# A change to a kernel

A Trainium2 kernel in raw Bass. Each change is traced through the code before it is run; then its result is given, and at the end why.

## The inputs

From the reference program:

~~~python
kernel_name = 'mk_adj_preln_d1_adj_r2_3db841'
_drawn_inputs = setup_inputs
def setup_inputs(seed: int=0):
    np.random.seed(seed)
    _w = jnp.asarray
    def _rec_inputs():
        import jax
        import jax.numpy as jnp
        _gk = jax.random.key(seed)
        x = -0.001547 + 1.001 * jax.random.normal(jax.random.fold_in(_gk, 1), (512, 128), jnp.float32)
        _a = jax.random.bernoulli(jax.random.fold_in(_gk, 2), 0.00390625, (512, 512))
        _a = jnp.logical_or(_a, jnp.swapaxes(_a, -1, -2))
        _a = jnp.logical_or(_a, jnp.eye(512, dtype=bool))
        adj = _a.astype(jnp.int32)
        return (x, adj)
    x, adj = _rec_inputs()
    def _L0_gnn_setup():
        import jax, jax.numpy as jnp
        import numpy as np
        BT, BN, D, H = (512, 512, 128, 8)
        DH = D // H
        key = jax.random.key(seed)
        ks = jax.random.split(key, 16)
        s = 1.0 / np.sqrt(D)
        return {'h_target': jax.random.normal(ks[0], (BT, D), jnp.float32), 'h_neigh': jax.random.normal(ks[1], (BN, D), jnp.float32), 'adjacency': jax.random.randint(ks[2], (BT, BN), 0, 2, jnp.int32), 'edge_types': jax.random.randint(ks[3], (BT, BN), 0, 2, jnp.int32), 'Wq': jax.random.normal(ks[4], (D, D), jnp.float32) * s, 'bq': jnp.zeros((D,), jnp.float32), 'Wk': jax.random.normal(ks[5], (D, D), jnp.float32) * s, 'bk': jnp.zeros((D,), jnp.float32), 'Wv': jax.random.normal(ks[6], (D, D), jnp.float32) * s, 'bv': jnp.zeros((D,), jnp.float32), 'Wo': jax.random.normal(ks[7], (D, D), jnp.float32) * s, 'bo': jnp.zeros((D,), jnp.float32), 'E': jax.random.normal(ks[8], (2, D), jnp.float32)}
    _L0_gnn_all = _L0_gnn_setup()
    _L0_gnn_in = {k: v for k, v in _L0_gnn_all.items() if k in ('h_neigh', 'Wq', 'bq', 'Wk', 'bk', 'Wv', 'bv', 'Wo', 'bo', 'E')}
    del _L0_gnn_all
    return {'x': x, 'adj': adj, 'L0_gnn_h_neigh': _L0_gnn_in['h_neigh'], 'L0_gnn_Wq': _L0_gnn_in['Wq'], 'L0_gnn_bq': _L0_gnn_in['bq'], 'L0_gnn_Wk': _L0_gnn_in['Wk'], 'L0_gnn_bk': _L0_gnn_in['bk'], 'L0_gnn_Wv': _L0_gnn_in['Wv'], 'L0_gnn_bv': _L0_gnn_in['bv'], 'L0_gnn_Wo': _L0_gnn_in['Wo'], 'L0_gnn_bo': _L0_gnn_in['bo'], 'L0_gnn_E': _L0_gnn_in['E']}
def setup_inputs(seed=0):
    import zlib
    import numpy as np
    out = dict(_drawn_inputs(seed))
    spreads = {'L0_gnn_bq': (0.0, 0.368),
     'L0_gnn_bk': (0.0, 0.8),
     'L0_gnn_bv': (0.0, 0.1),
     'L0_gnn_bo': (0.0, 0.1)}
    factors = {}
    for name, (base, spread) in spreads.items():
        noise = np.random.default_rng([zlib.crc32(name.encode()), seed]).standard_normal(out[name].shape)
        drawn = base * np.exp(spread * noise) if base else spread * noise
        out[name] = jnp.asarray(drawn.astype(out[name].dtype))
    for name, factor in factors.items():
        out[name] = (out[name] * factor).astype(out[name].dtype)
    return out
~~~

## The kernel

This version passes the check below.

~~~python
from contextlib import ExitStack
import concourse.bass as bass
from concourse import mybir
B, N, D, H = 512, 512, 128, 8
DH = D // H
P = 128
BT, NT = B // P, N // P
PARTS = 3
Q_SLOTS = (0, 1, 2, 0, 1, 0)
K_SLOTS = (2, 1, 0, 1, 0, 0)
Q_PLACES = (0, 1, 2)
K_PLACES = (2, 1, 0)
SLOT_RUNS = ((0, 3), (3, 2), (5, 1))
PICKED = 2
PAIR_ROWS = DH * len(Q_SLOTS)
MAX_ROWS = 2
STACK = PAIR_ROWS + MAX_ROWS
G = 2
HG = H // G
CT = P // HG
MASKED = -(2.0**30)
FLOOR = -(2.0**29)
TINY = 1e-30
EPS = 1e-5
A_BANKS = (0, 1, 7)
A_AHEAD = 8
B_BANKS = (2, 3, 4)
ACC_BANK, MAX_BANK, MISC_BANK = 5, 6, 7
PV_AT = H * NT - A_AHEAD
K_BANKS, Q_BANKS, HT_BANK, WARM_BANK, V_BANK = (0, 1), (2, 5), 3, 6, 7
PICK_BANKS = {"k": (4, 6), "q": (1, 3)}
POOL_TILE = 2
PIECES = ((0, 2), (2, BT - 2))
HALVES = 2
HB = B // HALVES
TAIL_ACC, TAIL_SUMS, TAIL_SPREAD, TAIL_OUT = (5, 0), (7, 6), (1, 2), (3, 4)
WARM_UP = 9
KEEP_WARM = 1
DVE_MASKED = H * NT - A_AHEAD
def gnn_kernel(nc, x_in, adj_b, adj_n, pack_k, pack_w, bias_rows, out):
    f32, bf16, i32 = mybir.dt.float32, mybir.dt.bfloat16, mybir.dt.int32
    ACT = mybir.ActivationFunctionType
    ALU = mybir.AluOpType
    ctx = ExitStack()
    with ctx:
        def sb(name, shape, dt=f32):
            return ctx.enter_context(nc.sbuf_tensor(name, shape, dt))
        def sem(name):
            return ctx.enter_context(nc.semaphore(name))
        part_dram = {
            "q": nc.dram_tensor("q_parts_dram", (PARTS, D, B), bf16, kind="Internal").ap(),
            "k": nc.dram_tensor("k_parts_dram", (PARTS, D, N), bf16, kind="Internal").ap(),
        }
        xt = sb("xt", [P, BT, D])
        xn = sb("xn", [P, BT, D])
        stats = sb("stats", [P, BT, 6])
        mean_var = sb("mean_var", [P, BT, 2])
        std = sb("std", [P, BT])
        rstd = sb("rstd", [P, BT])
        eps = sb("eps", [P, 1])
        warm = sb("warm", [P, 1])
        warm2 = sb("warm2", [P, 1])
        hT = sb("hT", [P, B])
        pk = sb("pk", [P, N + D + 4])
        hnT, wkT = pk[:, 0:N], pk[:, N:N + D]
        bq_col, bk_col, e1_col = (pk[:, N + D + i:N + D + i + 1] for i in range(3))
        pw = sb("pw", [P, 4 * D])
        wqT, wvT = pw[:, 0:D], pw[:, D:2 * D]
        brow = sb("brow", [P, 2 * D])
        bv_row, bo_row = brow[:, 0:D], brow[:, D:2 * D]
        msgT = sb("msgT", [P, N])
        parts = {"q": sb("q_parts", [P, PARTS, B], bf16), "k": sb("k_parts", [P, PARTS, N], bf16)}
        QS = sb("QS", [P, H, B], bf16)
        KS = sb("KS", [P, H, N], bf16)
        adj_b_sb = sb("adj_b_sb", [P, BT * N], i32)
        adj_n_sb = sb("adj_n_sb", [P, NT * B], i32)
        mask_b = sb("mask_b", [P, BT, N], bf16)
        mask_n = sb("mask_n", [P, NT, B], bf16)
        V = sb("V", [P, NT, H, CT])
        masked_scores = sb("masked_scores", [P, len(A_BANKS), N], bf16)
        masked_n = sb("masked_n", [P, H * NT - DVE_MASKED, B])
        row_max = sb("row_max", [P, H, BT])
        max_parts = sb("max_parts", [P, H, BT, MAX_ROWS], bf16)
        prob = sb("prob", [P, H, NT, B])
        ident = sb("ident", [P, P])
        ident16 = sb("ident16", [P, P], bf16)
        minus16 = sb("minus16", [P, P], bf16)
        warm_up = sb("warm_up", [P, 512], bf16)
        pick = {"q": sb("q_pick", [P, PARTS, PICKED, PAIR_ROWS], bf16),
                "k": sb("k_pick", [P, PARTS, PICKED, PAIR_ROWS], bf16)}
        pick_sum = sb("pick_sum", [P, HG])
        U = sb("U", [P, G, B])
        recip = sb("recip", [P, G, BT * HG])
        tiny = sb("tiny", [P, 1])
        ctxT = sb("ctxT", [P, G, B])
        resid = sb("resid", [P, BT, D])
        y = sb("y", [P, BT, D])
        ps = ctx.enter_context(nc.psum_tensor("ps", [P, 8, 512], f32))
        x_loaded, pk_loaded, pw_loaded, rows_loaded = (
            sem("x_loaded"), sem("pk_loaded"), sem("pw_loaded"), sem("rows_loaded"))
        adj_b_loaded, adj_n_loaded = sem("adj_b_loaded"), sem("adj_n_loaded")
        part_written = {"q": sem("q_part_written"), "k": sem("k_part_written")}
        stacked = {"q": sem("q_stacked"), "k": sem("k_stacked")}
        stored = [sem(f"stored{i}") for i in range(HALVES)]
        eps_set, idents_zero, idents_ready, pick_ready, ones_ready = (
            sem("eps_set"), sem("idents_zero"), sem("idents_ready"), sem("pick_ready"), sem("ones_ready"))
        msg_ready, stats_ready, mean_ready, std_ready, rstd_ready, xn_ready = (
            sem("msg_ready"), sem("stats_ready"), sem("mean_ready"), sem("std_ready"), sem("rstd_ready"),
            sem("xn_ready"))
        xT_ready, hT_ready = sem("xT_ready"), sem("hT_ready")
        projected = {"q": sem("q_projected"), "k": sem("k_projected")}
        part_ready = {"q": sem("q_part_ready"), "k": sem("k_part_ready")}
        part_taken = {"q": sem("q_part_taken"), "k": sem("k_part_taken")}
        half_ready = {"q": sem("q_half_ready"), "k": sem("k_half_ready")}
        half_taken = {"q": sem("q_half_taken"), "k": sem("k_half_taken")}
        picked = {"q": sem("q_picked"), "k": sem("k_picked")}
        pick_placed = {"q": sem("q_pick_placed"), "k": sem("k_pick_placed")}
        warm_set, picks_zero, picks_set = sem("warm_set"), sem("picks_zero"), sem("picks_set")
        v_projected, v_ready = sem("v_projected"), sem("v_ready")
        mask_b_ready, mask_n_ready, mask_b_pool_ready, mask_n_pool_ready = (
            sem("mask_b_ready"), sem("mask_n_ready"), sem("mask_b_pool_ready"), sem("mask_n_pool_ready"))
        masked_ready = sem("masked_ready")
        scores_b, max_found, high_ready, max_split, max_turned, max_placed = (
            sem("scores_b"), sem("max_found"), sem("high_ready"), sem("max_split"), sem("max_turned"),
            sem("max_placed"))
        scores_n, exp_done, pv_done, u_ready = sem("scores_n"), sem("exp_done"), sem("pv_done"), sem("u_ready")
        sums_turned, tiny_ready, recip_ready, recip_spread, ctx_ready = (
            sem("sums_turned"), sem("tiny_ready"), sem("recip_ready"), sem("recip_spread"), sem("ctx_ready"))
        out_projected, resid_ready, y_ready = sem("out_projected"), sem("resid_ready"), sem("y_ready")
        block = ctx.enter_context(nc.Block())
        @block.sync
        def _(sp):
            sp.dma_start(xt[:, :, :], x_in).then_inc(x_loaded, 16)
            sp.dma_start(pw[:, :], pack_w).then_inc(pw_loaded, 16)
            for name in ("k", "q"):
                sp.wait_ge(part_ready[name], PARTS)
                sp.wait_ge(half_ready[name], PARTS)
                sp.dma_start(part_dram[name].rearrange("s f b -> f s b"), parts[name][:, :, :]).then_inc(
                    part_written[name], 16)
            for name, stack, slots, places in (("k", KS, K_SLOTS, K_PLACES), ("q", QS, Q_SLOTS, Q_PLACES)):
                sp.wait_ge(part_written[name], 16)
                rows = part_dram[name].rearrange("s (d h) b -> (s d) h b", h=H)
                for slot, length in SLOT_RUNS:
                    place = places[slots[slot]]
                    sp.dma_start(stack[DH * slot:DH * (slot + length), PICKED:H, :],
                                 rows[DH * place:DH * (place + length), PICKED:H, :]).then_inc(stacked[name], 16)
            sp.wait_ge(y_ready, 1)
            sp.dma_start(out[:, 0:PIECES[0][1] * D], y[:, 0:PIECES[0][1], :]).then_inc(stored[0], 16)
            sp.wait_ge(stored[0], 16)
        @block.gpsimd
        def _(pool):
            nc.gpsimd.memset(eps[:, :], EPS).then_inc(eps_set, 1)
            nc.gpsimd.memset(ident[:, :], 0.0)
            nc.gpsimd.memset(ident16[:, :], 0.0)
            nc.gpsimd.memset(minus16[:, :], 0.0)
            nc.gpsimd.memset(pick_sum[:, :], 0.0).then_inc(idents_zero, 1)
            pool.wait_ge(idents_zero, 1)
            for m, value in ((ident16, 1.0), (ident, 1.0), (minus16, -1.0)):
                nc.gpsimd.affine_select(out=m[:, :], in_=m[:, :], compare_op=ALU.not_equal, fill=value, base=0,
                                        pattern=[[-1, P]], channel_multiplier=1).then_inc(idents_ready, 1)
            nc.gpsimd.affine_select(out=pick_sum[:, :], in_=pick_sum[:, :], compare_op=ALU.not_equal, fill=1.0,
                                    base=-DH, pattern=[[-CT, HG]], channel_multiplier=1).then_inc(pick_ready, 1)
            nc.gpsimd.memset(V[:, :, :, :], 1.0).then_inc(ones_ready, 1)
            nc.gpsimd.memset(tiny[:, :], TINY).then_inc(tiny_ready, 1)
            pool.wait_ge(tiny_ready, 1)
            for j in range(HG):
                nc.gpsimd.memset(tiny[j * CT:j * CT + DH, :], 0.0).then_inc(tiny_ready, 1)
            pool.wait_ge(ones_ready, 1)
            nc.gpsimd.memset(KS[PAIR_ROWS:STACK, :, :], 1.0).then_inc(ones_ready, 1)
            pool.wait_ge(ones_ready, 2)
            pool.wait_ge(x_loaded, 16)
            pool.wait_ge(rows_loaded, 16)
            nc.gpsimd.tensor_tensor(resid[:, :, :], xt[:, :, :],
                                    bo_row.rearrange("p (t c) -> p t c", t=1).to_broadcast([P, BT, D]),
                                    ALU.add).then_inc(resid_ready, 1)
            pool.wait_ge(adj_b_loaded, 16)
            pool.wait_ge(resid_ready, 1)
            for t in range(POOL_TILE, BT):
                nc.gpsimd.tensor_scalar(mask_b[:, t, :], adj_b_sb[:, t * N:(t + 1) * N], 0.0, MASKED,
                                        ALU.is_equal, ALU.mult).then_inc(mask_b_pool_ready, 1)
            pool.wait_ge(adj_n_loaded, 16)
            for t in range(POOL_TILE, NT):
                nc.gpsimd.tensor_scalar(mask_n[:, t, :], adj_n_sb[:, t * B:(t + 1) * B], 0.0, MASKED,
                                        ALU.is_equal, ALU.mult).then_inc(mask_n_pool_ready, 1)
            for h in range(H):
                pool.wait_ge(max_found, (h + 1) * BT)
                nc.gpsimd.tensor_copy(max_parts[:, h, :, 0], row_max[:, h, :]).then_inc(high_ready, 1)
                pool.wait_ge(high_ready, h + 1)
                nc.gpsimd.tensor_tensor(max_parts[:, h, :, 1], row_max[:, h, :], max_parts[:, h, :, 0],
                                        ALU.subtract).then_inc(max_split, 1)
        @block.scalar
        def _(act):
            act.dma_start(pk[:, :], pack_k).then_inc(pk_loaded, 16)
            act.dma_start(brow[:, :], bias_rows.to_broadcast([P, 2 * D])).then_inc(rows_loaded, 16)
            act.dma_start(adj_b_sb[:, :], adj_b).then_inc(adj_b_loaded, 16)
            act.dma_start(adj_n_sb[:, :], adj_n).then_inc(adj_n_loaded, 16)
            act.wait_ge(eps_set, 1)
            nc.scalar.activation(warm[:, :], eps[:, :], ACT.Sqrt)
            def take_part(name, bank, bias, place, n):
                if n == 0:
                    act.wait_ge(projected[name], 1)
                else:
                    act.wait_ge(part_taken[name], n)
                nc.scalar.activation(parts[name][:, place, 0:HB], ps[:, bank, 0:HB], ACT.Identity,
                                     bias=bias).then_inc(part_ready[name], 1)
            def place_stack(name, stack, h):
                act.wait_ge(picked[name], h + 1)
                nc.scalar.activation(stack[0:PAIR_ROWS, h, :], ps[0:PAIR_ROWS, PICK_BANKS[name][h], :],
                                     ACT.Copy).then_inc(pick_placed[name], 1)
            act.wait_ge(mean_ready, 1)
            nc.scalar.activation(std[:, :], mean_var[:, :, 1], ACT.Sqrt, bias=eps[:, :]).then_inc(std_ready, 1)
            for n in range(PARTS):
                take_part("k", K_BANKS[0], bk_col, K_PLACES[n], n)
            for n in range(PARTS):
                take_part("q", Q_BANKS[0], bq_col, Q_PLACES[n], n)
                if n == 0:
                    place_stack("k", KS, 0)
            place_stack("q", QS, 0)
            place_stack("q", QS, 1)
            nc.scalar.activation(warm2[:, :], eps[:, :], ACT.Exp)
            def place_max(h):
                act.wait_ge(max_turned, h + 1)
                nc.scalar.activation(QS[PAIR_ROWS:STACK, h, :], ps[PAIR_ROWS:STACK, MAX_BANK, :],
                                     ACT.Copy).then_inc(max_placed, 1)
            place_max(0)
            for h in range(H):
                for t in range(NT):
                    k = h * NT + t
                    if k == PV_AT + NT - 1:
                        act.wait_ge(pv_done, 1)
                        act.wait_ge(tiny_ready, 1 + HG)
                        nc.scalar.activation(U[:, 0, :], ps[:, ACC_BANK, :], ACT.Identity,
                                             bias=tiny[:, :]).then_inc(u_ready, 1)
                    if k < DVE_MASKED:
                        act.wait_ge(scores_n, k + 1)
                        scores = ps[:, B_BANKS[k % len(B_BANKS)], :]
                    else:
                        act.wait_ge(masked_ready, k + 1 - DVE_MASKED)
                        scores = masked_n[:, k - DVE_MASKED, :]
                    nc.scalar.activation(prob[:, h, t, :], scores, ACT.Exp, scale=DH ** -0.5).then_inc(exp_done, 1)
                    if t == 1 and h + 1 < H:
                        place_max(h + 1)
            for i, (first, tiles) in enumerate(PIECES):
                act.wait_ge(pv_done, 2 + i)
                nc.scalar.activation(U[:, 1, first * P:(first + tiles) * P], ps[:, TAIL_ACC[i], 0:tiles * P],
                                     ACT.Identity, bias=tiny[:, :]).then_inc(u_ready, 1)
            act.wait_ge(y_ready, 2)
            act.dma_start(out[:, PIECES[1][0] * D:BT * D], y[:, PIECES[1][0]:BT, :]).then_inc(stored[1], 16)
            act.wait_ge(stored[1], 16)
        @block.vector
        def _(dve):
            nc.vector.memset(warm_up[:, :], 1.0).then_inc(warm_set, 1)
            nc.vector.memset(pick["q"][:, :, :, :], 0.0).then_inc(picks_zero, 1)
            nc.vector.memset(pick["k"][:, :, :, :], 0.0).then_inc(picks_zero, 1)
            dve.wait_ge(picks_zero, 2)
            dve.wait_ge(idents_ready, 1)
            by_head = ident16[:, :].rearrange("p (d h) -> p h d", h=H)
            for name, slots in (("q", Q_SLOTS), ("k", K_SLOTS)):
                for slot in range(len(slots)):
                    last = nc.vector.tensor_copy(
                        pick[name][:, slots[slot], :, DH * slot:DH * (slot + 1)], by_head[:, 0:PICKED, :])
            last.then_inc(picks_set, 1)
            dve.wait_ge(x_loaded, 16)
            for t in range(BT):
                last = nc.vector.bn_stats(stats[:, t, :], xt[:, t, :])
            last.then_inc(stats_ready, 1)
            dve.wait_ge(stats_ready, 1)
            for t in range(BT):
                last = nc.vector.bn_aggr(mean_var[:, t, :], stats[:, t, :])
            last.then_inc(mean_ready, 1)
            dve.wait_ge(pk_loaded, 16)
            nc.vector.tensor_scalar(msgT[:, :], hnT, e1_col, None, ALU.add).then_inc(msg_ready, 1)
            dve.wait_ge(std_ready, 1)
            nc.vector.reciprocal(rstd[:, :], std[:, :]).then_inc(rstd_ready, 1)
            dve.wait_ge(mean_ready, 1)
            dve.wait_ge(rstd_ready, 1)
            for t in range(BT):
                nc.vector.tensor_scalar(xn[:, t, :], xt[:, t, :], mean_var[:, t, 0:1], rstd[:, t:t + 1],
                                        ALU.subtract, ALU.mult).then_inc(xn_ready, 1)
            def take_part(name, bank, bias, place, n):
                if n == 0:
                    dve.wait_ge(projected[name], 2)
                else:
                    dve.wait_ge(half_taken[name], n)
                nc.vector.tensor_scalar(parts[name][:, place, HB:B], ps[:, bank, 0:HB], bias, None,
                                        ALU.add).then_inc(half_ready[name], 1)
            def place_v(t):
                nc.vector.tensor_tensor(
                    V[:, t, :, 0:DH], ps[:, V_BANK, t * D:(t + 1) * D].rearrange("p (h d) -> p h d", h=H),
                    bv_row.rearrange("p (h d) -> p h d", h=H), ALU.add).then_inc(v_ready, 1)
            take_part("k", K_BANKS[1], bk_col, K_PLACES[0], 0)
            dve.wait_ge(xT_ready, 1)
            nc.vector.tensor_scalar(hT[:, :], ps[:, HT_BANK, :], 0.0, None, ALU.max).then_inc(hT_ready, 1)
            take_part("k", K_BANKS[1], bk_col, K_PLACES[1], 1)
            dve.wait_ge(adj_b_loaded, 16)
            nc.vector.tensor_scalar(mask_b[:, 0:POOL_TILE, :],
                                    adj_b_sb[:, 0:POOL_TILE * N].rearrange("p (t n) -> p t n", n=N), 0.0, MASKED,
                                    ALU.is_equal, ALU.mult).then_inc(mask_b_ready, 1)
            take_part("k", K_BANKS[1], bk_col, K_PLACES[2], 2)
            dve.wait_ge(v_projected, 2)
            dve.wait_ge(ones_ready, 1)
            dve.wait_ge(rows_loaded, 16)
            for n in range(PARTS):
                take_part("q", Q_BANKS[1], bq_col, Q_PLACES[n], n)
                place_v(n)
            place_v(NT - 1)
            dve.wait_ge(picked["k"], PICKED)
            nc.vector.tensor_copy(KS[0:PAIR_ROWS, 1, :], ps[0:PAIR_ROWS, PICK_BANKS["k"][1], :]).then_inc(
                pick_placed["k"], 1)
            dve.wait_ge(adj_n_loaded, 16)
            nc.vector.tensor_scalar(mask_n[:, 0:POOL_TILE, :],
                                    adj_n_sb[:, 0:POOL_TILE * B].rearrange("p (t b) -> p t b", b=B), 0.0,
                                    MASKED, ALU.is_equal, ALU.mult).then_inc(mask_n_ready, 1)
            dve.wait_ge(mask_b_ready, 1)
            for h in range(H):
                for t in range(BT):
                    k = h * BT + t
                    if h == 0 and t >= POOL_TILE:
                        dve.wait_ge(mask_b_pool_ready, t + 1 - POOL_TILE)
                    dve.wait_ge(scores_b, k + 1)
                    nc.vector.tensor_tensor_reduce(
                        out=masked_scores[:, k % len(A_BANKS), :], in0=ps[:, A_BANKS[k % len(A_BANKS)], :], in1=mask_b[:, t, :],
                        scale=1.0, scalar=FLOOR, op0=ALU.add, op1=ALU.max,
                        accum_out=row_max[:, h, t:t + 1]).then_inc(max_found, 1)
            def invert_sums(step, bank, g, first, tiles):
                at = slice(first * HG, (first + tiles) * HG)
                dve.wait_ge(sums_turned, step + 1)
                nc.vector.reciprocal(recip[:, g, at], ps[:, bank, at]).then_inc(recip_ready, 1)
            def normalise(step, bank, g, first, tiles):
                at = slice(first * P, (first + tiles) * P)
                dve.wait_ge(recip_spread, step + 1)
                nc.vector.tensor_tensor(ctxT[:, g, at], ps[:, bank, at], U[:, g, at], ALU.mult).then_inc(ctx_ready, 1)
            def mask_scores(k):
                dve.wait_ge(scores_n, k + 1)
                nc.vector.tensor_tensor(masked_n[:, k - DVE_MASKED, :], ps[:, B_BANKS[k % len(B_BANKS)], :],
                                        mask_n[:, k % NT, :], ALU.add).then_inc(masked_ready, 1)
            for k in range(DVE_MASKED, H * NT - 1):
                mask_scores(k)
            invert_sums(0, MISC_BANK, 0, 0, BT)
            mask_scores(H * NT - 1)
            normalise(0, MISC_BANK, 0, 0, BT)
            invert_sums(1, TAIL_SUMS[0], 1, *PIECES[0])
            def finish(i):
                tiles = slice(PIECES[i][0], sum(PIECES[i]))
                dve.wait_ge(resid_ready, 1)
                dve.wait_ge(out_projected, 1 + i)
                nc.vector.tensor_tensor(y[:, tiles, :],
                                        ps[:, TAIL_OUT[i], :].rearrange("p (t c) -> p t c", t=BT)[:, tiles, :],
                                        resid[:, tiles, :], ALU.add).then_inc(y_ready, 1)
            normalise(1, TAIL_SPREAD[0], 1, *PIECES[0])
            invert_sums(2, TAIL_SUMS[1], 1, *PIECES[1])
            normalise(2, TAIL_SPREAD[1], 1, *PIECES[1])
            finish(0)
            finish(1)
        @block.tensor
        def _(pe):
            pe.wait_ge(warm_set, 1)
            for _ in range(WARM_UP):
                nc.tensor.matmul(ps[:, WARM_BANK, :], warm_up[:, 0:P], warm_up[:, :], start=True, stop=True)
            pe.wait_ge(idents_ready, 3)
            def take_away(name, banks, place, n):
                for i, ready, taken in ((0, part_ready, part_taken), (1, half_ready, half_taken)):
                    pe.wait_ge(ready[name], n + 1)
                    nc.tensor.matmul(ps[:, banks[i], 0:HB], minus16[:, :],
                                     parts[name][:, place, i * HB:(i + 1) * HB], start=False, stop=n == PARTS - 2,
                                     skip_group_check=True).then_inc(taken[name], 1)
            def project(name, banks, weights, operand):
                for i in range(HALVES):
                    nc.tensor.matmul(ps[:, banks[i], 0:HB], weights, operand[:, i * HB:(i + 1) * HB], start=True,
                                     stop=False, skip_group_check=True).then_inc(projected[name], 1)
            def pick_heads(name, places, h, n):
                last = nc.tensor.matmul(ps[0:PAIR_ROWS, PICK_BANKS[name][h], :], pick[name][:, n, h, :],
                                        parts[name][:, places[n], :], start=n == 0, stop=n == PARTS - 1)
                if n == PARTS - 1:
                    last.then_inc(picked[name], 1)
            pe.wait_ge(msg_ready, 1)
            project("k", K_BANKS, wkT, msgT)
            for t in range(BT):
                pe.wait_ge(xn_ready, t + 1)
                last = nc.tensor.transpose(ps[:, HT_BANK, t * P:(t + 1) * P], xn[:, t, :], ident[:, :])
            last.then_inc(xT_ready, 1)
            pe.wait_ge(pw_loaded, 16)
            def project_v(tiles):
                for t in tiles:
                    last = nc.tensor.matmul(ps[:, V_BANK, t * D:(t + 1) * D], msgT[:, t * P:(t + 1) * P], wvT,
                                            start=True, stop=True)
                last.then_inc(v_projected, 1)
            project_v((0, 1))
            take_away("k", K_BANKS, K_PLACES[0], 0)
            project_v((2, 3))
            pe.wait_ge(hT_ready, 1)
            project("q", Q_BANKS, wqT, hT)
            take_away("k", K_BANKS, K_PLACES[1], 1)
            pe.wait_ge(picks_set, 1)
            pe.wait_ge(part_ready["k"], PARTS)
            pe.wait_ge(half_ready["k"], PARTS)
            for n in range(PARTS):
                pick_heads("k", K_PLACES, 0, n)
            take_away("q", Q_BANKS, Q_PLACES[0], 0)
            for n in range(PARTS):
                pick_heads("k", K_PLACES, 1, n)
            take_away("q", Q_BANKS, Q_PLACES[1], 1)
            pe.wait_ge(part_ready["q"], PARTS)
            pe.wait_ge(half_ready["q"], PARTS)
            for h in range(PICKED):
                for n in range(PARTS):
                    pick_heads("q", Q_PLACES, h, n)
            def score_by_target(h, t):
                k = h * BT + t
                if A_BANKS[k % len(A_BANKS)] == V_BANK:
                    pe.wait_ge(v_ready, NT)
                if k >= len(A_BANKS):
                    pe.wait_ge(max_found, k + 1 - len(A_BANKS))
                nc.tensor.matmul(ps[:, A_BANKS[k % len(A_BANKS)], :], QS[0:PAIR_ROWS, h, t * P:(t + 1) * P],
                                 KS[0:PAIR_ROWS, h, :], start=True, stop=True).then_inc(scores_b, 1)
            def turn_max(h):
                pe.wait_ge(max_split, h + 1)
                if h >= 1:
                    pe.wait_ge(max_placed, h)
                for t in range(BT):
                    last = nc.tensor.matmul(ps[PAIR_ROWS:STACK, MAX_BANK, t * P:(t + 1) * P], max_parts[:, h, t, :],
                                            minus16[:, :], start=True, stop=True)
                last.then_inc(max_turned, 1)
            def score_by_neighbour(h, t):
                k = h * NT + t
                bank = ps[:, B_BANKS[k % len(B_BANKS)], :]
                before = k - len(B_BANKS)
                if before >= DVE_MASKED:
                    pe.wait_ge(masked_ready, before + 1 - DVE_MASKED)
                elif before >= 0:
                    pe.wait_ge(exp_done, before + 1)
                if k < DVE_MASKED:
                    if k == 0:
                        pe.wait_ge(mask_n_ready, 1)
                    if POOL_TILE <= k < NT:
                        pe.wait_ge(mask_n_pool_ready, k + 1 - POOL_TILE)
                    nc.tensor.matmul(bank, ident16[:, :], mask_n[:, t, :], start=True, stop=False)
                if t == 0:
                    pe.wait_ge(max_placed, h + 1)
                nc.tensor.matmul(bank, KS[0:STACK, h, t * P:(t + 1) * P], QS[0:STACK, h, :], start=k >= DVE_MASKED,
                                 stop=True).then_inc(scores_n, 1)
            def first_product_with_v(t):
                pe.wait_ge(exp_done, (HG - 1) * NT + t + 1)
                for j in range(HG):
                    last = nc.tensor.matmul(ps[j * CT:(j + 1) * CT, ACC_BANK, :], V[:, t, j, :], prob[:, j, t, :],
                                            start=t == 0, stop=t == NT - 1, tile_position=(0, j * CT))
                if t == NT - 1:
                    last.then_inc(pv_done, 1)
            def last_product_with_v(i, t):
                pe.wait_ge(exp_done, (H - 1) * NT + t + 1)
                first, tiles = PIECES[i]
                for j in range(HG):
                    last = nc.tensor.matmul(ps[j * CT:(j + 1) * CT, TAIL_ACC[i], 0:tiles * P], V[:, t, HG + j, :],
                                            prob[:, HG + j, t, first * P:(first + tiles) * P], start=t == 0,
                                            stop=t == NT - 1, tile_position=(0, j * CT))
                if t == NT - 1:
                    last.then_inc(pv_done, 1)
            def turn_sums(step, bank, g, first, tiles):
                pe.wait_ge(u_ready, step + 1)
                for t in range(first, first + tiles):
                    last = nc.tensor.matmul(ps[:, bank, t * HG:(t + 1) * HG], U[:, g, t * P:(t + 1) * P],
                                            pick_sum[:, :], start=True, stop=True)
                last.then_inc(sums_turned, 1)
            def spread_recip(step, bank, g, first, tiles):
                pe.wait_ge(recip_ready, step + 1)
                for t in range(first, first + tiles):
                    for j in range(HG):
                        last = nc.tensor.matmul(
                            ps[j * CT:(j + 1) * CT, bank, t * P:(t + 1) * P],
                            recip[:, g, t * HG + j:t * HG + j + 1].to_broadcast([P, CT]), ident[:, :],
                            start=True, stop=True, tile_position=(0, j * CT))
                last.then_inc(recip_spread, 1)
            def project_out(i, g):
                pe.wait_ge(ctx_ready, 1 if g == 0 else 2 + i)
                first, tiles = PIECES[i]
                for t in range(first, first + tiles):
                    last = nc.tensor.matmul(ps[:, TAIL_OUT[i], t * D:(t + 1) * D], ctxT[:, g, t * P:(t + 1) * P],
                                            pw[:, (2 + g) * D:(3 + g) * D], start=g == 0 and t == first, stop=g == G - 1,
                                            skip_group_check=True)
                if g == G - 1:
                    last.then_inc(out_projected, 1)
            pe.wait_ge(pick_placed["k"], 1)
            pe.wait_ge(pick_placed["q"], 1)
            for k in range(A_AHEAD):
                if k == BT:
                    pe.wait_ge(pick_placed["k"], PICKED)
                    pe.wait_ge(pick_placed["q"], PICKED)
                score_by_target(k // BT, k % BT)
                if k == BT + 2:
                    turn_max(0)
                for _ in range(KEEP_WARM):
                    nc.tensor.matmul(ps[:, ACC_BANK, :], ident16[:, :], warm_up[:, :], start=True, stop=True)
            pe.wait_ge(ones_ready, 2)
            pe.wait_ge(pick_ready, 1)
            pe.wait_ge(v_ready, NT)
            for k in range((H - 1) * NT):
                if k + A_AHEAD == PICKED * BT:
                    pe.wait_ge(stacked["k"], 16 * len(SLOT_RUNS))
                    pe.wait_ge(stacked["q"], 16 * len(SLOT_RUNS))
                if k + A_AHEAD < H * BT:
                    score_by_target((k + A_AHEAD) // BT, (k + A_AHEAD) % BT)
                score_by_neighbour(k // NT, k % NT)
                if k % NT == NT - 2 and k // NT + 1 < H:
                    turn_max(k // NT + 1)
                if k >= PV_AT:
                    first_product_with_v(k - PV_AT)
            pe.wait_ge(max_found, H * BT)
            score_by_neighbour(H - 1, 0)
            score_by_neighbour(H - 1, 1)
            score_by_neighbour(H - 1, 2)
            turn_sums(0, MISC_BANK, 0, 0, BT)
            last_product_with_v(0, 0)
            score_by_neighbour(H - 1, 3)
            spread_recip(0, MISC_BANK, 0, 0, BT)
            last_product_with_v(0, 1)
            last_product_with_v(0, 2)
            last_product_with_v(0, 3)
            pe.wait_ge(max_placed, H)
            pe.wait_ge(exp_done, H * NT)
            project_out(0, 0)
            project_out(1, 0)
            last_product_with_v(1, 0)
            turn_sums(1, TAIL_SUMS[0], 1, *PIECES[0])
            last_product_with_v(1, 1)
            last_product_with_v(1, 2)
            last_product_with_v(1, 3)
            spread_recip(1, TAIL_SPREAD[0], 1, *PIECES[0])
            turn_sums(2, TAIL_SUMS[1], 1, *PIECES[1])
            spread_recip(2, TAIL_SPREAD[1], 1, *PIECES[1])
            project_out(0, 1)
            project_out(1, 1)
def kernel(x, adj, L0_gnn_h_neigh, L0_gnn_Wq, L0_gnn_bq, L0_gnn_Wk, L0_gnn_bk, L0_gnn_Wv, L0_gnn_bv, L0_gnn_Wo,
           L0_gnn_bo, L0_gnn_E):
    import numpy as np
    import concourse.bacc as bacc
    from concourse.bass_utils import run_bass_kernel_spmd
    x, adj, hn = np.asarray(x), np.asarray(adj), np.asarray(L0_gnn_h_neigh)
    Wq, Wk, Wv, Wo = (np.asarray(w) for w in (L0_gnn_Wq, L0_gnn_Wk, L0_gnn_Wv, L0_gnn_Wo))
    bq, bk, bv, bo = (np.asarray(b) for b in (L0_gnn_bq, L0_gnn_bk, L0_gnn_bv, L0_gnn_bo))
    E = np.asarray(L0_gnn_E)
    def by_dim(w):
        return w.reshape(H, DH, -1).transpose(1, 0, 2).reshape(D, -1)
    wo = np.zeros((G, HG, CT, D), Wo.dtype)
    wo[:, :, :DH] = Wo.T.reshape(G, HG, DH, D)
    cols = [by_dim(bq), by_dim(bk), E[1][:, None], np.zeros((D, 1), E.dtype)]
    arrays = {
        "x_dram": x.reshape(P, BT * D),
        "adj_b_dram": adj.reshape(P, BT * N),
        "adj_n_dram": adj.reshape(P, BT, NT, P).transpose(3, 2, 1, 0).reshape(P, NT * B),
        "pack_k_dram": np.concatenate([hn.T, by_dim(Wk).T, *cols], axis=1),
        "pack_w_dram": np.concatenate([by_dim(Wq).T, Wv.T, *wo.reshape(G, P, D)], axis=1),
        "bias_rows_dram": np.concatenate([bv, bo])[None],
    }
    arrays = {n: np.ascontiguousarray(a) for n, a in arrays.items()}
    nc = bacc.Bacc("TRN2", target_bir_lowering=False, num_devices=1)
    args = [nc.dram_tensor(n, a.shape, mybir.dt.from_np(a.dtype), kind="ExternalInput").ap() for n, a in arrays.items()]
    out = nc.dram_tensor("out_dram", (P, BT * D), mybir.dt.float32, kind="ExternalOutput").ap()
    gnn_kernel(nc, *args, out)
    r = run_bass_kernel_spmd(nc, [arrays], core_ids=[0])
    return r.results[0]["out_dram"].reshape(B, D)
~~~

## The check

Each version is built for the chip and then run in the instruction-level simulator with its race detector on. The run must end, and the outputs must be finite and agree with the reference within bounds. A version can fail by a data race, a semaphore race, a deadlock, NaN or inf, wrong values, a read of memory that it has not written, or a refusal by the build. The simulator fills memory that was never written with NaN and refuses most reads of bytes that still belong to an earlier tile.

## Change 1, to the kernel above

~~~diff
--- before.py
+++ after.py
@@ -168,26 +168,30 @@
             pool.wait_ge(ones_ready, 1)
             nc.gpsimd.memset(KS[PAIR_ROWS:STACK, :, :], 1.0).then_inc(ones_ready, 1)
             pool.wait_ge(ones_ready, 2)
-            pool.wait_ge(x_loaded, 16)
-            pool.wait_ge(rows_loaded, 16)
-            nc.gpsimd.tensor_tensor(resid[:, :, :], xt[:, :, :],
-                                    bo_row.rearrange("p (t c) -> p t c", t=1).to_broadcast([P, BT, D]),
-                                    ALU.add).then_inc(resid_ready, 1)
             pool.wait_ge(adj_b_loaded, 16)
-            pool.wait_ge(resid_ready, 1)
             for t in range(POOL_TILE, BT):
                 nc.gpsimd.tensor_scalar(mask_b[:, t, :], adj_b_sb[:, t * N:(t + 1) * N], 0.0, MASKED,
                                         ALU.is_equal, ALU.mult).then_inc(mask_b_pool_ready, 1)
             pool.wait_ge(adj_n_loaded, 16)
-            for t in range(POOL_TILE, NT):
+            def add_pool_mask(t):
                 nc.gpsimd.tensor_scalar(mask_n[:, t, :], adj_n_sb[:, t * B:(t + 1) * B], 0.0, MASKED,
                                         ALU.is_equal, ALU.mult).then_inc(mask_n_pool_ready, 1)
+            for t in range(POOL_TILE, NT - 1):
+                add_pool_mask(t)
             for h in range(H):
                 pool.wait_ge(max_found, (h + 1) * BT)
                 nc.gpsimd.tensor_copy(max_parts[:, h, :, 0], row_max[:, h, :]).then_inc(high_ready, 1)
                 pool.wait_ge(high_ready, h + 1)
                 nc.gpsimd.tensor_tensor(max_parts[:, h, :, 1], row_max[:, h, :], max_parts[:, h, :, 0],
                                         ALU.subtract).then_inc(max_split, 1)
+                if h == 0:
+                    add_pool_mask(NT - 1)
+                if h == 2:
+                    pool.wait_ge(x_loaded, 16)
+                    pool.wait_ge(rows_loaded, 16)
+                    nc.gpsimd.tensor_tensor(resid[:, :, :], xt[:, :, :],
+                                            bo_row.rearrange("p (t c) -> p t c", t=1).to_broadcast([P, BT, D]),
+                                            ALU.add).then_inc(resid_ready, 1)
         @block.scalar
         def _(act):
             act.dma_start(pk[:, :], pack_k).then_inc(pk_loaded, 16)
@@ -203,20 +207,24 @@
                     act.wait_ge(part_taken[name], n)
                 nc.scalar.activation(parts[name][:, place, 0:HB], ps[:, bank, 0:HB], ACT.Identity,
                                      bias=bias).then_inc(part_ready[name], 1)
-            def place_stack(name, stack, h):
-                act.wait_ge(picked[name], h + 1)
-                nc.scalar.activation(stack[0:PAIR_ROWS, h, :], ps[0:PAIR_ROWS, PICK_BANKS[name][h], :],
-                                     ACT.Copy).then_inc(pick_placed[name], 1)
             act.wait_ge(mean_ready, 1)
             nc.scalar.activation(std[:, :], mean_var[:, :, 1], ACT.Sqrt, bias=eps[:, :]).then_inc(std_ready, 1)
             for n in range(PARTS):
                 take_part("k", K_BANKS[0], bk_col, K_PLACES[n], n)
             for n in range(PARTS):
                 take_part("q", Q_BANKS[0], bq_col, Q_PLACES[n], n)
-                if n == 0:
-                    place_stack("k", KS, 0)
-            place_stack("q", QS, 0)
-            place_stack("q", QS, 1)
+                if n == 1:
+                    act.wait_ge(picked["k"], 1)
+                    nc.scalar.activation(KS[0:PAIR_ROWS, 0, :], ps[0:PAIR_ROWS, PICK_BANKS["k"][0], :],
+                                         ACT.Copy).then_inc(pick_placed["k"], 1)
+            act.wait_ge(picked["q"], 1)
+            for i in range(HALVES):
+                nc.scalar.activation(QS[0:PAIR_ROWS, 0, i * HB:(i + 1) * HB],
+                                     ps[0:PAIR_ROWS, PICK_BANKS["q"][0], i * HB:(i + 1) * HB],
+                                     ACT.Copy).then_inc(pick_placed["q"], 1)
+            act.wait_ge(picked["q"], 2)
+            nc.scalar.activation(QS[0:PAIR_ROWS, 1, :], ps[0:PAIR_ROWS, PICK_BANKS["q"][1], :],
+                                 ACT.Copy).then_inc(pick_placed["q"], 1)
             nc.scalar.activation(warm2[:, :], eps[:, :], ACT.Exp)
             def place_max(h):
                 act.wait_ge(max_turned, h + 1)
@@ -285,6 +293,7 @@
                 nc.vector.tensor_scalar(parts[name][:, place, HB:B], ps[:, bank, 0:HB], bias, None,
                                         ALU.add).then_inc(half_ready[name], 1)
             def place_v(t):
+                dve.wait_ge(v_projected, NT)
                 nc.vector.tensor_tensor(
                     V[:, t, :, 0:DH], ps[:, V_BANK, t * D:(t + 1) * D].rearrange("p (h d) -> p h d", h=H),
                     bv_row.rearrange("p (h d) -> p h d", h=H), ALU.add).then_inc(v_ready, 1)
@@ -297,20 +306,18 @@
                                     adj_b_sb[:, 0:POOL_TILE * N].rearrange("p (t n) -> p t n", n=N), 0.0, MASKED,
                                     ALU.is_equal, ALU.mult).then_inc(mask_b_ready, 1)
             take_part("k", K_BANKS[1], bk_col, K_PLACES[2], 2)
-            dve.wait_ge(v_projected, 2)
             dve.wait_ge(ones_ready, 1)
             dve.wait_ge(rows_loaded, 16)
-            for n in range(PARTS):
-                take_part("q", Q_BANKS[1], bq_col, Q_PLACES[n], n)
-                place_v(n)
-            place_v(NT - 1)
+            take_part("q", Q_BANKS[1], bq_col, Q_PLACES[0], 0)
+            place_v(0)
+            place_v(1)
+            take_part("q", Q_BANKS[1], bq_col, Q_PLACES[1], 1)
+            place_v(2)
+            place_v(3)
+            take_part("q", Q_BANKS[1], bq_col, Q_PLACES[2], 2)
             dve.wait_ge(picked["k"], PICKED)
             nc.vector.tensor_copy(KS[0:PAIR_ROWS, 1, :], ps[0:PAIR_ROWS, PICK_BANKS["k"][1], :]).then_inc(
                 pick_placed["k"], 1)
-            dve.wait_ge(adj_n_loaded, 16)
-            nc.vector.tensor_scalar(mask_n[:, 0:POOL_TILE, :],
-                                    adj_n_sb[:, 0:POOL_TILE * B].rearrange("p (t b) -> p t b", b=B), 0.0,
-                                    MASKED, ALU.is_equal, ALU.mult).then_inc(mask_n_ready, 1)
             dve.wait_ge(mask_b_ready, 1)
             for h in range(H):
                 for t in range(BT):
@@ -322,6 +329,12 @@
                         out=masked_scores[:, k % len(A_BANKS), :], in0=ps[:, A_BANKS[k % len(A_BANKS)], :], in1=mask_b[:, t, :],
                         scale=1.0, scalar=FLOOR, op0=ALU.add, op1=ALU.max,
                         accum_out=row_max[:, h, t:t + 1]).then_inc(max_found, 1)
+                    if k == BT - 1:
+                        dve.wait_ge(adj_n_loaded, 16)
+                        nc.vector.tensor_scalar(
+                            mask_n[:, 0:POOL_TILE, :],
+                            adj_n_sb[:, 0:POOL_TILE * B].rearrange("p (t b) -> p t b", b=B), 0.0, MASKED,
+                            ALU.is_equal, ALU.mult).then_inc(mask_n_ready, 1)
             def invert_sums(step, bank, g, first, tiles):
                 at = slice(first * HG, (first + tiles) * HG)
                 dve.wait_ge(sums_turned, step + 1)
@@ -364,8 +377,8 @@
                     nc.tensor.matmul(ps[:, banks[i], 0:HB], minus16[:, :],
                                      parts[name][:, place, i * HB:(i + 1) * HB], start=False, stop=n == PARTS - 2,
                                      skip_group_check=True).then_inc(taken[name], 1)
-            def project(name, banks, weights, operand):
-                for i in range(HALVES):
+            def project(name, banks, weights, operand, halves):
+                for i in halves:
                     nc.tensor.matmul(ps[:, banks[i], 0:HB], weights, operand[:, i * HB:(i + 1) * HB], start=True,
                                      stop=False, skip_group_check=True).then_inc(projected[name], 1)
             def pick_heads(name, places, h, n):
@@ -374,37 +387,42 @@
                 if n == PARTS - 1:
                     last.then_inc(picked[name], 1)
             pe.wait_ge(msg_ready, 1)
-            project("k", K_BANKS, wkT, msgT)
+            project("k", K_BANKS, wkT, msgT, (0, 1))
             for t in range(BT):
                 pe.wait_ge(xn_ready, t + 1)
                 last = nc.tensor.transpose(ps[:, HT_BANK, t * P:(t + 1) * P], xn[:, t, :], ident[:, :])
             last.then_inc(xT_ready, 1)
             pe.wait_ge(pw_loaded, 16)
-            def project_v(tiles):
-                for t in tiles:
-                    last = nc.tensor.matmul(ps[:, V_BANK, t * D:(t + 1) * D], msgT[:, t * P:(t + 1) * P], wvT,
-                                            start=True, stop=True)
-                last.then_inc(v_projected, 1)
-            project_v((0, 1))
+            def project_v(t):
+                nc.tensor.matmul(ps[:, V_BANK, t * D:(t + 1) * D], msgT[:, t * P:(t + 1) * P], wvT, start=True,
+                                 stop=True).then_inc(v_projected, 1)
+            project_v(0)
             take_away("k", K_BANKS, K_PLACES[0], 0)
-            project_v((2, 3))
+            project_v(1)
+            project_v(2)
             pe.wait_ge(hT_ready, 1)
-            project("q", Q_BANKS, wqT, hT)
+            project("q", Q_BANKS, wqT, hT, (0,))
             take_away("k", K_BANKS, K_PLACES[1], 1)
+            project("q", Q_BANKS, wqT, hT, (1,))
+            project_v(3)
             pe.wait_ge(picks_set, 1)
+            pick_heads("k", K_PLACES, 0, 0)
+            pick_heads("k", K_PLACES, 0, 1)
+            take_away("q", Q_BANKS, Q_PLACES[0], 0)
             pe.wait_ge(part_ready["k"], PARTS)
             pe.wait_ge(half_ready["k"], PARTS)
-            for n in range(PARTS):
-                pick_heads("k", K_PLACES, 0, n)
-            take_away("q", Q_BANKS, Q_PLACES[0], 0)
-            for n in range(PARTS):
-                pick_heads("k", K_PLACES, 1, n)
+            pick_heads("k", K_PLACES, 0, 2)
+            pick_heads("k", K_PLACES, 1, 0)
             take_away("q", Q_BANKS, Q_PLACES[1], 1)
+            pick_heads("k", K_PLACES, 1, 1)
+            pick_heads("k", K_PLACES, 1, 2)
+            pick_heads("q", Q_PLACES, 0, 0)
+            pick_heads("q", Q_PLACES, 0, 1)
             pe.wait_ge(part_ready["q"], PARTS)
             pe.wait_ge(half_ready["q"], PARTS)
-            for h in range(PICKED):
-                for n in range(PARTS):
-                    pick_heads("q", Q_PLACES, h, n)
+            pick_heads("q", Q_PLACES, 0, 2)
+            for n in range(PARTS):
+                pick_heads("q", Q_PLACES, 1, n)
             def score_by_target(h, t):
                 k = h * BT + t
                 if A_BANKS[k % len(A_BANKS)] == V_BANK:
@@ -482,9 +500,11 @@
             pe.wait_ge(pick_placed["k"], 1)
             pe.wait_ge(pick_placed["q"], 1)
             for k in range(A_AHEAD):
+                if k == BT // HALVES:
+                    pe.wait_ge(pick_placed["q"], HALVES)
                 if k == BT:
                     pe.wait_ge(pick_placed["k"], PICKED)
-                    pe.wait_ge(pick_placed["q"], PICKED)
+                    pe.wait_ge(pick_placed["q"], HALVES + 1)
                 score_by_target(k // BT, k % BT)
                 if k == BT + 2:
                     turn_max(0)
~~~

### Trace

1. The diff, hunk by hunk.
- Pool: `resid` moves after the h=2 maximum split. `mask_n` tile 3 moves after the h=0 split. Tile 2 stays early.
- ACT: `place_stack` is unrolled. The KS head 0 copy moves after q part 1. The QS head 0 copy becomes two 256-column halves, each incrementing `pick_placed["q"]`. The QS head 1 copy is the third increment.
- DVE: `place_v` waits for `v_projected` 4. The q parts and V tiles are reordered. The `mask_n` tiles 0-1 move after k=3 of the maximum loop.
- PE: `project` takes `halves`. `project_v` handles one tile and increments once each. The picks and `take_away` calls are interleaved.
- PE score prologue: a wait for `pick_placed["q"]` 2 is added at k=2, and the wait at k=4 becomes 3.

2. Pool. Does the moved `resid` still have its inputs? `pool.wait_ge(x_loaded, 16)` and `pool.wait_ge(rows_loaded, 16)` move with it. The reader is `finish`, which waits for `resid_ready` 1. The removed `pool.wait_ge(resid_ready, 1)` protected only mask writes, which touch other buffers. For `mask_n` tile 3, PE at k=3 waits for `mask_n_pool_ready` 2. Pool reaches that after `max_found` 4, and those four maxima need only scores k=0..3, which the prologue issues before any neighbour score. Nothing here loops.

3. DVE `mask_n` tiles 0-1. They are now written at k=3, and PE first reads them at neighbour k=0 behind `mask_n_ready` 1. DVE reaches k=3 once `scores_b` is 4 and `mask_b_pool_ready` is 2, and neither depends on `mask_n`. PE's prologue score k=6 needs `max_found` 4, which the k=3 reduce supplies before the mask operation. The order is acyclic.

4. V projection. There are now four increments, at tiles 0, 1, 2 and 3, all from PE. `dve.wait_ge(v_projected, NT)` needs 4, which comes after the last write into bank 7, so DVE reads bank 7 with no later V write. Can DVE block PE before tile 3? Before the first `place_v`, DVE does q part 0, which needs `projected["q"]` 2. PE issues `project("q", ..., (1,))` and `project_v(3)` without needing any q part. Before those, `take_away("k", ..., 1)` needs both k halves at 2. DVE's k part 1 comes earlier in its stream and needs `half_taken["k"]` 1, already given. This place is sound.

5. PE interleaving of the picks.
- `pick_heads("k", ..., 0, 0)` and `(0, 1)` read k parts 0 and 1. `take_away("k", ..., 1)` has waited for `part_ready` 2 and `half_ready` 2, so both are written.
- Part 2 is read after the waits for 3.
- `take_away("q", ..., 0)` needs both q halves at 1. ACT gets there after k part 2 (`part_taken["k"]` 2, given) and DVE after its k part 2.
- ACT at n=1 takes q part 1 on `part_taken["q"]` 1, then waits for `picked["k"]` 1. PE reaches k pick (0, 2) without needing anything ACT issues after that wait.
- `take_away("q", ..., 1)` needs q part 1, issued before ACT's wait. No deadlock appears.

6. Banks of the earlier q picks. Head 0 goes to bank 1, formerly `K_BANKS[1]`. DVE's last read of that bank is k part 2, which raises `half_ready["k"]` to 3, and PE has waited for 3. Head 1 goes to bank 3, formerly the hT bank, whose read finished with `hT_ready`. q parts 0 and 1 were confirmed by `take_away("q", ..., 1)`, and part 2 comes after the waits for 3. These writes are ordered.

7. `pick_placed["k"]`. ACT and DVE both increment it. Could DVE's head 1 increment satisfy PE's wait for 1 first? ACT issues the KS head 0 copy before q part 2, and PE waits for `part_ready["q"]` 3 before finishing the q picks. The Trainium skill's PSUM page states that the ScalarE queue is strict FIFO. The semaphore travels on the copy itself, and the wait for 1 follows that chain. The count still reaches `PICKED` at k=4.

8. `pick_placed["q"]` in the prologue. Values: first half of head 0 gives 1, second half gives 2, head 1 gives 3. PE waits for 1, then runs:
- k=0: reads `QS[0:96, 0, 0:128]`, covered by the first half, and writes `A_BANKS[0]` = bank 0. ACT's last read of bank 0 is k part 2, confirmed by `part_ready["k"]` 3. Sound.
- k=1: reads `QS[0:96, 0, 128:256]`, also within the first half, and writes `A_BANKS[1]` = bank 1.
- k=2: waits for 2, and writes bank 7 behind `v_ready` 4.
- k=4: waits for 3, and reads head 1.
So the operand reads of QS are all covered.

9. Is the destination at k=1 free? Bank 1 is `PICK_BANKS["q"][0]`. ACT's second half copy reads `ps[0:PAIR_ROWS, 1, 256:512]` and increments the semaphore to 2. The score at k=1 writes `ps[:, 1, 0:512]` on all 128 partitions with `start=True`. It therefore overwrites columns 256:512 on partitions 0-95, which that copy reads.

10. What orders them? Between PE's wait for 1 and score k=1 lie score k=0 and one `KEEP_WARM` matmul into bank 5, with no wait on ACT. Inside `score_by_target(0, 1)`, the `V_BANK` test is false (bank 1, not 7), and `k >= len(A_BANKS)` is false (1 < 3). The line `if k == BT // HALVES` adds its wait only at k=2. The earlier waits for `part_ready["q"]` 3 and for `pick_placed["k"]` 1 concern ACT instructions before the QS copies. ACT's FIFO does not hold PE back. Nothing makes the second half copy finish before the k=1 write. Formerly one whole-bank copy had to finish before `pick_placed["q"]` reached 1, so the bank was free.

11. Does the partial order still save it in the form of a quadrant or column split? The overlap is the same bytes. The PSUM page also says that TensorE writing and ScalarE reading one bank × quadrant raises a collision, even in disjoint columns. A matmul into bank 1 beside the second half read breaks both rules.

12. Remaining places. Neighbour scores use banks 2, 3 and 4 only after the waits for 3 and for `PICKED`. `turn_max(0)` uses bank 6 partitions 96-97, after head 1 of k has been placed. `finish` still waits for `resid_ready`. None of these fails.

13. Weighing. The orders of Pool, DVE, V and the picks hold, and no cycle was found. The fault is the k=1 score into bank 1, permitted after only half of that bank has been copied out. The lack of ordering is structural, on every schedule. Wrong values in `QS` head 0 would be a consequence, but a race detector meets the unordered accesses first. The forecast is a data race on PSUM bank 1 between TensorE's write and ScalarE's read.

Verdict before the run: it fails with a data race (chance of passing: 4 in 100).

### Result

The version failed with a data race.

~~~text
PsumBankConflict: PSUM bank conflict (core 0): PE WRITE(ps) and the earlier Activation READ(ps) both use PSUM bank 1, partitions 0-31, and nothing orders them: the earlier instruction is Activation instruction #15 and engine PE is only synchronized with Activation instructions through #14.
Prior Instruction I-168 : ACT Activation out=[dt.bfloat16@QS_set+256:[[4096, 96], [1, 256]]] in=[dt.float32@ps_set+768:[[4096, 96], [1, 256]], 0, 1, 0] func=ActivationFunctionType.Copy  update:S[q_pick_placed]++1
Current Instruction I-501 :  PE Matmult out=[dt.float32@ps_set+512:[[4096, 128], [1, 512]]] in=[dt.bfloat16@KS_set:[[4096, 96], [1, 512]], dt.bfloat16@QS_set+128:[[4096, 96], [1, 128]]] start_tensor_calc=True stop_tensor_calc=True tile_size=(128, 128) tile_position=(0, 0)  update:S[scores_b]++1
~~~

## Trying a fix

Steps 9 and 10 found this fault: Activation #15 (I-168) is the second half copy, reading `ps_set+768`, the upper half of bank 1; PE I-501 is score k=1, and PE knows ACT only through #14. Exchanging banks 1 and 7 keeps two scores behind the first half. As a precaution DVE's increment of step 7, which was ordered after neither PE's wait nor ACT's increment, is also put behind ACT's.

~~~diff
--- before.py
+++ after.py
@@ -23,5 +23,5 @@
 TINY = 1e-30
 EPS = 1e-5
-A_BANKS = (0, 1, 7)
+A_BANKS = (0, 7, 1)
 A_AHEAD = 8
 B_BANKS = (2, 3, 4)
@@ -317,4 +317,5 @@
             take_part("q", Q_BANKS[1], bq_col, Q_PLACES[2], 2)
             dve.wait_ge(picked["k"], PICKED)
+            dve.wait_ge(pick_placed["k"], 1)
             nc.vector.tensor_copy(KS[0:PAIR_ROWS, 1, :], ps[0:PAIR_ROWS, PICK_BANKS["k"][1], :]).then_inc(
                 pick_placed["k"], 1)
~~~

Score k=1 now goes to bank 7 behind `v_ready` 4, and k=2 reaches bank 1 behind both half copies. Writer and reader index the same tuple, so reuse stays three scores apart, and the tail waits for every maximum. DVE's new wait needs only ACT's KS head 0 copy, which depends on pick (0, 2), so no cycle arises. A remaining risk is another ordering slip in the rearranged prologue that the first failure hid. Chance of passing: 90 in 100.

The patched version passed the check.

The run confirms that exchanging banks 1 and 7 cures the reported conflict, and it found no deadlock in the check; the patched version was not run on a chip. Scores k=0 and k=1 still start behind the first half copy. `dve.wait_ge(pick_placed["k"], 1)` was not tested alone, so no run shows its need; it only orders the two increments. It gives up any overlap of DVE's KS head 1 copy with ACT's KS head 0 copy.

## Why change 1 failed

The Trainium skill's PSUM page gives the rule that decides: a TensorE write and a ScalarE read in one bank × quadrant at the same time raise `PSUM_COLLISION`, and the hardware does not stall either. Before the change a single whole-bank copy raised `pick_placed["q"]` to 1, so PE's first wait freed all of bank 1. A chip would be harmed if the two overlap in time, with wrong `QS` values possible (not run).

The trace in hindsight. Steps 9 and 10 decided it, and the failing run bears them out. Step 11's quadrant claim matches the PSUM page. Step 7 shows that ACT's KS head 0 copy is done before PE scores, through `part_ready["q"]` 3. It does not order DVE's increment of the same semaphore after PE's wait or after ACT's increment; the patched version adds the second of these orders, though PE's wait for 1 is already met by ACT's increment, which PE knows through `part_ready["q"]` 3, and no run reported a race there. The changes weighed in steps 2 to 6 (moved `resid` and masks, `v_projected` 4, interleaved picks) stand in the patched version, so the check accepts them; a chip has not been run.

To carry over. When one copy out of a PSUM bank is split into parts that each increment the semaphore, check not only that the part read next is ready but that every later write by another engine waits for each part whose bank and quadrants it touches.
